# A change to a kernel

A Trainium2 kernel in raw Bass. Each change is traced through the code before it is run; then its result is given, and at the end why.

## The inputs

From the reference program:

~~~python
kernel_name = 'mk_gnn_ffn_d1_gnn_r8_0ffe34'
~~~

The reference program's inputs, by name, type and shape:

~~~text
x: float32 [6250, 256]
src: int32 [100000]
dst: int32 [100000]
L0_gnn_W: float32 [256, 256]
L0_gnn_att_src: float32 [8, 32]
L0_gnn_att_dst: float32 [8, 32]
L0_gnn_bias: float32 [256]
L0_gnn_ln_scale: float32 [256]
L0_gnn_ln_bias: float32 [256]
L0_ffn_W_gat: float32 [256, 16]
L0_ffn_att_src: float32 [4, 4]
L0_ffn_att_dst: float32 [4, 4]
L0_ffn_b_gat: float32 [16]
L0_ffn_ln_gamma: float32 [16]
L0_ffn_ln_beta: float32 [16]
L0_ffn_W1: float32 [4, 256, 512]
L0_ffn_b1: float32 [4, 512]
L0_ffn_W2: float32 [4, 512, 256]
L0_ffn_b2: float32 [4, 256]
L0_ffn_edge_index: int32 [2, 131072]
~~~

## The kernel

This version passes the check below. Parts that the changes do not touch are left out, as marked.

~~~python
import concourse.bass as bass
from concourse import mybir
from contextlib import ExitStack
N = 6250
T = 49
NP = T * 128
D = 256
BLK = 128
CH = 4
NSL = 4
CG = 8
HB = 512
# ... lines 13 to 16 left out
class Tick:
    def __init__(self, sem):
        self.sem, self.n = sem, 0
    def one(self):
        self.n += 1
        return self.sem, 1
    def now(self):
        return self.sem, self.n
class Graph:
    pass
def build(nc, x_d, src_d, dst_d, W_d, as_d, ad_d, bias_d, lns_d, lnb_d, Wg_d, gas_d, gad_d, bg_d, gam_d, bet_d,
          W1_d, b1_d, W2_d, b2_d, ei_d, out_d):
    f32, i32, u32, i16, u16, f16, b16 = (mybir.dt.float32, mybir.dt.int32, mybir.dt.uint32, mybir.dt.int16, mybir.dt.uint16,
# ... lines 30 to 34 left out
    with ctx:
        def sb(name, shape, dt=f32):
            return ctx.enter_context(nc.sbuf_tensor(name, shape, dt))
# ... lines 38 to 41 left out
        def sems(names):
            return [sem(n) for n in names.split()]
        flags = sb("flags", [1, 16], i32)
        g1, g2 = Graph(), Graph()
        g1.n, g1.E, g1.J, g1.H, g1.C = 1, 100000, 782, 8, 32
        g2.n, g2.E, g2.J, g2.H, g2.C = 2, 131072, 1024, 4, 4
        for q in (g1, g2):
# ... lines 49 to 55 left out
            q.table = nc.dram_tensor(f"table{q.n}", (NP, q.P), f32).ap()
# ... lines 57 to 66 left out
        J1, K1, NC1 = g1.J, g1.K, g1.NCH
# ... lines 68 to 72 left out
        g1.idx = idx1f[:, 0:NC1].bitcast(u32)
        g2.idx = sb("idx2", [128, NC2], u32)
# ... lines 75 to 79 left out
        x_f = sb("x_sb", [128, T * D])
        x_sb = x_f[:, :].rearrange("p (t d) -> p t d", d=D)
        acc1 = big[:, :].rearrange("p (t r) -> p t r", r=g1.R)
        acc2f = sb("acc2", [128, (T + 1) * g2.AR])
        acc2 = acc2f[:, :].rearrange("p (t r) -> p t r", r=g2.AR)
        xT = acc1
        early = sb("early", [128, 4608])
        Wt = early[:, 0:512].rearrange("p (k d) -> p k d", k=2)
        attB = early[:, 512:1024].rearrange("p (k d) -> p k d", k=2)
        fold = early[:, 1024:1536].rearrange("p (k d) -> p k d", k=2)
        xn = early[:, 1536:2048].rearrange("p (k d) -> p k d", k=2)
        xTb = early[:, 2048:2560].rearrange("p (s k n) -> p s k n", s=2, k=2)
# ... lines 92 to 97 stand in the diff
        b2B = sb("b2B", [128, 4, D])
        b1c = sb("b1c", [128, 4, 4])
        iota = sb("iota", [128, 128])
        ident = sb("ident", [128, 128])
        ident16 = sb("ident16", [128, 128], b16)
# ... lines 103 to 105 left out
        rmask = sb("rmask", [128, 1])
        epsc = sb("epsc", [128, 1])
        iota16 = sb("iota16", [128, NC2], f16)
        cnt, tot, pre, nch, dd, off = (sb(n, [128, T]) for n in ("cnt", "tot", "pre", "nch", "dd", "off"))
        junk = sb("junk", [128, 2 * T])
# ... lines 111 to 118 left out
        mv1 = sb("mv1", [128, T, 2])
        rs1 = sb("rs1", [128, T])
# ... lines 121 to 127 stand in the diff
        Sall = sb("Sall", [128, 3072])
        Sb = Sall[:, 0:2048].rearrange("p (s c n) -> p s c n", s=NSL, c=CH)
# ... lines 130 to 132 left out
        ST1 = STb[:, :].bitcast(b16).rearrange("p (s c n) -> p s c n", s=2, c=CG)
        G1 = Gb[:, :, :, :].rearrange("p s c r -> p (s c r)").rearrange("p (s c r) -> p s c r", s=2, c=CG)
        tab31f = early[:, 0:1200].bitcast(b16)
# ... lines 136 to 139 left out
        bst = Sall[:, 392:392 + 6 * T].rearrange("p (t w) -> p t w", w=6)
# ... lines 141 to 147 left out
        pbank = [pb(f"pb{i}", [128, 512]) for i in range(8)]
# ... lines 149 to 191 left out
        tabw = g2.dl[:, 600:984].bitcast(b16).rearrange("p (s n) -> p s n", s=2)
# ... lines 193 to 201 left out
        l_e1, l_e2, l_x, l_w, l_row, l_blk, l_tm1, l_tml1, l_tm2, l_tml2 = sems(
            "l_e1 l_e2 l_x l_w l_row l_blk l_tm1 l_tml1 l_tm2 l_tml2")
# ... lines 204 to 210 stand in the diff
        xs = {n: sem("x_" + n) for n in ("v", "p", "z", "m", "go_p", "end_p")}
        l_g = sems("l_g0 l_g1")
        l_d1, s_dlT, v_oT, p_tp, a_w32, p_ad, v_z, a_ex, v_msg, p_sum, v_add = sems(
            "l_d1 s_dlT v_oT p_tp a_w32 p_ad v_z a_ex v_msg p_sum v_add")
        l_dr = sems("l_dr0 l_dr1")
        s_bF, v_mk, p_mk, s_dg, p_tot2, s_tm2, s_tails, s_base, p_ps, v_pk = sems(
# ... lines 217 to 223 stand in the diff
        tail2 = dict(zip(names2.split(), sems(" ".join(n + "z" for n in names2.split()))))
        main2["l_g"], tail2["l_g"] = sems("l_gg0 l_gg1 l_gg2"), sems("l_gz0 l_gz1 l_gz2")
        main2["l_dr"], tail2["l_dr"] = sems("l_dq0 l_dq1"), sems("l_dz0 l_dz1")
        p_d2, a_d2, l_d2 = sems("p_d2 a_d2 l_d2")
        l_w1, l_y = sems("l_w10 l_w11"), sems("l_y0 l_y1 l_y2")
        p_up, a_gel, p_dn, v_y = sems("p_up a_gel p_dn v_y")
        s_sc, a_sc, v_out, l_o = sems("s_sc a_sc v_out l_o")
        l_yr = sems("l_yr0 l_yr1 l_yr2 l_yr3 l_yr4 l_yr5")
        DONE2 = SECT[0] * W2
        def sort_order():
            yield 2000, [("keys",)]
# ... lines 235 to 294 left out
        for bi, (_, gi) in enumerate(blk):
# ... lines 296 to 306 left out
        def sp_tile_map(sp, q, made, value, lt, ll):
            sp.wait_ge(made, value)
            for w in range(2):
                for k in range(q.K):
                    sp.dma_start(q.tm_d[(w * q.K + k) * 128:(w * q.K + k + 1) * 128].rearrange("(p o) -> p o", o=1),
                                 tci[:, w, k:k + 1]).then_inc(lt, 16)
            sp.wait_ge(lt, 16 * 2 * q.K)
            sp.dma_start(q.tm, q.tm_d.rearrange("(a n) -> a n", a=1)).then_inc(ll, 16)
        def sp_ffn(sp, op):
            if op[0] == "weights":
                ei = op[1]
                s = ei % 2
                if ei >= 2:
# ... lines 320 to 329 stand in the diff
                sp.dma_start(W2s[:, s, :, :], W2_d[ei].rearrange("(f p) d -> p f d", p=128)).then_inc(l_w1[s], 16)
            if op[0] == "down":
                _, bi, j = op
# ... lines 333 to 358 left out
        def sync_program(sp):
# ... lines 360 to 421 left out
            for k in range(4):
                sp.dma_start(x_sb[:, 12 * k:12 * k + 12, :], xv[:, 12 * k:12 * k + 12, :]).then_inc(l_x2[k], 16)
            sp.wait_ge(s_xz, 1)
            sp.dma_start(x_sb[0:N - 48 * 128, 48, :], x_d[48 * 128:N, :]).then_inc(l_x2[4], 16)
# ... lines 426 to 435 stand in the diff
            sp.wait_ge(l_d2, 32)
            for step in ffn_steps[0:PRE2]:
                for op in step:
                    sp_ffn(sp, op)
            sp_edges2(sp, main2, 0, SECT[0], 0, True)
            reg = sp.alloc_register("sp_tail")
            for n in range(NSEC):
                sp.wait_ge(s_tails, NSEC)
                sp.load([reg], flags[0:1, 4 + n:5 + n])
                with sp.If_ne(reg, 0):
                    sp.wait_ge(main2["v_ad"], DONE2)
# ... lines 447 to 481 left out
        def g_true_peaks(g, q, flagged, ready):
            reg = g.alloc_register(f"g_peak{q.n}")
            rows = (big if q.n == 1 else early)[:, 0:q.NCH * q.H].rearrange("p (c h) -> p c h", h=q.H)
            g.wait_ge(s_flag, flagged)
            g.load([reg], flags[0:1, q.n:q.n + 1])
            with g.If_ne(reg, 0):
                g.wait_ge(s_ready, ready)
                g.wait_ge(l_ta[q.n - 1], 16)
                for c in range(q.NCH):
                    g.indirect_dma_start(out=rows[:, c, :], out_offset=None, in_=q.asrc,
                                         in_offset=bass.IndirectOffsetOnAxis(ap=q.idx[:, c:c + 1], axis=0)).then_inc(
                        l_tg[q.n - 1], 16)
            g.free_register(reg)
# ... lines 495 to 500 stand in the diff
                    c = i * W2 + k
                    g.indirect_dma_start(out=Gt2[s][:, k, :], out_offset=None, in_=g2.table,
                                         in_offset=bass.IndirectOffsetOnAxis(ap=g2.idx[:, c:c + 1], axis=0)).then_inc(m["l_g"][s], 16)
        def pool_program(g):
            imp = dict(allow_small_or_imprecise_dtypes=True)
            g.iota(iota[:, :], [[1, 128]], base=0, channel_multiplier=0, **imp).then_inc(s_c, 1)
            g.iota(pidx[:, :], [[128, 9]], base=0, channel_multiplier=1, **imp).then_inc(s_c, 1)
# ... lines 508 to 514 stand in the diff
            g.affine_select(out=rmask[:, :], in_=ones[:, 0:1], compare_op=ALU.is_gt, fill=0.0, base=N - 48 * 128,
                            pattern=[[0, 1]], channel_multiplier=-1).then_inc(s_c, 1)
# ... lines 517 to 525 left out
            with g.If_ne(reg, 0):
# ... lines 527 to 529 left out
                for j in range(J1):
                    g.indirect_dma_start(out=slots1, out_offset=bass.IndirectOffsetOnAxis(ap=bI1.bitcast(u32)[:, j:j + 1], axis=0),
                                         in_=payu[:, j, :], in_offset=None, bounds_check=BLK * NC1 - 1,
# ... lines 533 to 536 left out
            g.wait_ge(l_h[0], 16 * 25)
            g.wait_ge(l_h[1], 16 * 24)
            for i in range(NG1):
                for k in range(CG):
                    c = i * CG + k
                    if i >= 2 and k % 4 == 0:
# ... lines 543 to 553 stand in the diff
                g.wait_ge(s_tails, NSEC)
                g.load([reg], flags[0:1, 4 + n:5 + n])
                with g.If_ne(reg, 0):
                    g.wait_ge(main2["v_ad"], DONE2)
                    g_edges2(g, tail2, SECT[n], SECT[n + 1], SECT[0])
            g.free_register(reg)
        def a_features(a, q, i, m, rs, nb):
            if i < T:
# ... lines 562 to 572 stand in the diff
                if m2 >= 2:
                    a.wait_ge(l_h[m2 % 2], 16 * (m2 // 2))
                a.copy(hrow[:, m2 % 2, 0:q.R], pbank[2 + m2 % 2][:, 0:q.R]).then_inc(a_hc, 1)
        def a_sort(a, op):
            if op[0] == "onehots":
# ... lines 578 to 583 left out
                a.activation(Ad[n], iota16[:, 0:128], ACT.Abs, scale=-1.0, bias=laneF[:, j:j + 1]).then_inc(a_av, 1)
                a.wait_ge(a_av, 2 * j + 1)
                a.activation(Av[n], Ad[n], ACT.Relu, scale=nuF[:, j:j + 1], bias=uF[:, j:j + 1]).then_inc(a_av, 1)
        def a_ffn(a, op):
            if op[0] == "up" and op[3] == 1:
                _, bi, f, _ = op
# ... lines 590 to 594 left out
                a.activation(hh[:, bi % 2, f, 0:nt * 128], pbank[b][:, 0:nt * 128], ACT.Gelu,
                             bias=b1c[:, ei, f:f + 1]).then_inc(a_gel, 1)
        def a_edges2(a, m, lo, hi, base, fill, tag):
# ... lines 598 to 611 left out
            for i in range(lo, hi + 2):
                for u in range(4):
                    if u == 0 and lo <= i - 1 < hi:
                        r = i - 1 - base
                        a.wait_ge(m["v_z"], 4 * r + 4)
                        a.activation(Gt2[(i - 1) % 3][:, :, 16:20], z2[(i - 1) % 2], ACT.Exp).then_inc(m["a_ex"], 1)
# ... lines 618 to 623 left out
                            nf += 1
# ... lines 625 to 631 stand in the diff
            for i in range(T + 2):
                a_features(a, g1, i, i, rs1, nb1)
            for i in range(NG1 + 1):
                if i >= 1:
                    e = i - 1
                    a.wait_ge(v_z, 4 * e + 4)
                    a.activation(G1[:, e % 2, :, 256:264], z1b[:, e % 2, :, :], ACT.Exp).then_inc(a_ex, 1)
                if i < NG1:
# ... lines 640 to 642 left out
                    a.copy(S1[:, i % 2, :, :].rearrange("p c n -> p (c n)"), pbank[0][:, :].bitcast(b16)).then_inc(a_w32, 1)
# ... lines 644 to 646 left out
            for h, (kn, rows) in enumerate(((4, 128), (4, 128), (1, NC2 - 1024))):
# ... lines 648 to 679 stand in the diff
            for step in ffn_steps[0:PRE2]:
                for op in step:
                    a_ffn(a, op)
            a.wait_ge(s_tab, 2)
            a.wait_ge(l_tml2, 16)
            a_edges2(a, main2, 0, SECT[0], 0, True, "b")
            reg = a.alloc_register("a_tail")
            for n in range(NSEC):
                a.wait_ge(s_tails, NSEC)
                a.load([reg], flags[0:1, 4 + n:5 + n])
                with a.If_ne(reg, 0):
                    a.wait_ge(main2["v_ad"], DONE2)
# ... lines 692 to 694 left out
            for n in range(1, LATE_OPS + 1):
                if n == LATE_SQRT:
                    a.wait_ge(s_sc, 1)
                    a.activation(late_ct, late_ct, ACT.Sqrt, scale=1.0 / 16, bias=epsc[:, :]).then_inc(a_sc, 1)
                if n == LATE_EXP:
                    a.wait_ge(s_sc, 2)
                    a.activation(late_r1, late_r1, ACT.Exp).then_inc(a_sc, 1)
# ... lines 702 to 704 left out
                at += 2
# ... lines 706 to 712 stand in the diff
        sq = late2[:, 0:784].rearrange("p (t c) -> p t c", t=T)
        sc4 = late2[:, 784:980].rearrange("p (t c) -> p t c", t=T)
# ... lines 715 to 759 stand in the diff
        def p_peaks(pe, q, n):
            H = q.H
            pe.wait_ge(s_pk, 2 * n + 1)
            pe.transpose(pbank[4][0:2 * H, 0:128], small[:, 0:2 * H], ident[:, :]).then_inc(p_pk, 1)
            pe.wait_ge(s_pk, 2 * n + 2)
            pe.matmul(pbank[4][:, 128:128 + 2 * H], ones[0:2 * H, :], small[0:2 * H, 0:2 * H], start=True, stop=True).then_inc(p_pk, 1)
        def peak_views(q):
            H = q.H
            return (Sb[:, 0, 1, 0:1], Sb[:, 0, 1, 8:8 + H],
                    (big if q.n == 1 else early)[:, 0:q.NCH * H].rearrange("p (c h) -> p c h", h=H), Sb[:, 1, 0, :],
                    Sb[:, 2:4, :, :].rearrange("p s c n -> p (s c n)")[:, 0:H * 128].rearrange("p (h n) -> p h n", n=128))
        def p_true_peaks(pe, q, flagged, ready):
            H = q.H
            xd, xr, rows, Z, ZH = peak_views(q)
# ... lines 774 to 817 left out
        def p_ffn(pe, op):
            if op[0] == "up":
                _, bi, f, k = op
# ... lines 821 to 832 left out
            if op[0] == "down":
                _, bi, j = op
# ... lines 835 to 844 left out
        def p_edges2(pe, m, lo, hi, base, fill):
# ... lines 846 to 857 left out
            for i in range(lo, hi + 2):
                for u in range(4):
                    for k in range(CH):
# ... lines 861 to 874 left out
                        if fill:
                            for op in ffn_at(nf):
# ... lines 877 to 883 stand in the diff
            pe.matmul(pbank[2][:, 0:1], ones[:, :], small[:, 0:1], start=True, stop=True).then_inc(p_flag, 1)
            pe.wait_ge(s_flag, 1)
            for i in range(T + 1):
                p_features(pe, g1, Wx1, i, i)
            p_peaks(pe, g1, 0)
            for n, (b, w) in enumerate(((5, 0), (6, 1))):
                z3 = (tmp(4, f32, 896) if w == 0 else tmp(3, f32, 896)).rearrange("p (k n) -> p k n", n=128)
                for h, k0 in enumerate((0, 4)):
                    kn = min(4, K1 - k0)
                    pe.wait_ge(s_map, 1 if n == 0 and h == 0 else 1 + 2 * n + h)
                    for k in range(kn):
                        t = pe.transpose(pbank[b][:, k * 128:k * 128 + 128], z3[:, k0 + k, :], ident[:, :])
# ... lines 896 to 899 left out
            for i in range(NG1 + 1):
# ... lines 901 to 917 left out
                for k in range(CG):
                    c = (i - 1) * CG + k
                    if c >= 0:
# ... lines 921 to 923 left out
                        if c >= 3:
                            pe.wait_ge(v_add, c - 2)
# ... lines 926 to 932 left out
            for k in range(K2):
                n = min(128, NC2 - 128 * k)
# ... lines 935 to 944 stand in the diff
            pe.wait_ge(s_start2, 1)
# ... lines 946 to 948 left out
            p_edges2(pe, main2, 0, SECT[0], 0, True)
            reg = pe.alloc_register("p_tail")
            for n in range(NSEC):
                pe.wait_ge(s_tails, NSEC)
                pe.load([reg], flags[0:1, 4 + n:5 + n])
                with pe.If_ne(reg, 0):
                    pe.wait_ge(main2["v_ad"], DONE2)
# ... lines 956 to 960 left out
        def vector_program(v):
# ... lines 962 to 995 left out
            v.memset(tmp(0, i32), 0).then_inc(s_stage, 1)
# ... lines 997 to 1003 stand in the diff
            v.tensor_copy(bF1, bI1).then_inc(*c.one())
# ... lines 1005 to 1075 left out
            for i in range(T + 2):
                if 0 <= i - 1 < T:
                    m1 = i - 1
# ... lines 1079 to 1082 left out
                if 0 <= i - 2 < T:
                    m2 = i - 2
# ... lines 1085 to 1141 left out
            def rows(i):
# ... lines 1143 to 1185 left out
            for n in range(NC1 - LAG, NC1):
# ... lines 1187 to 1189 left out
            rec = Sall[:, 0:392].rearrange("p (t h) -> p t h", h=8)
            v.memset(x_sb[:, T - 1, :], 0.0).then_inc(s_xz, 1)
            v.wait_ge(v_add, NC1)
            v.tensor_scalar(rec[:, :, :], acc1[:, 0:T, 256:264], 1e-16, None, ALU.add).then_inc(*c.one())
# ... lines 1194 to 1276 stand in the diff
            v.wait_ge(s_ready, 2)
            v_true_peaks(v, g2, True)
            finish_shift(v, c, g2)
            tab2 = g2.tab[:, 0:T * 8].rearrange("p (t w) -> p t w", t=T)
            zo = small4[:, :].rearrange("p (t h) -> p t h", h=4)
            v.tensor_tensor(zo, acc2[:, 0:T, 16:20], tab2[:, :, 0:4], ALU.add).then_inc(*c.one())
# ... lines 1283 to 1285 left out
            v.tensor_tensor(zo, zo, tab2[:, :, 4:8], ALU.subtract).then_inc(s_self, 1)
# ... lines 1287 to 1316 left out
            def col(ap, n):
                return ap.unsqueeze(2).broadcast_to([128, T, n])
            r1, m1, ct = late_r1, late_m1, late_ct
# ... lines 1320 to 1419 left out
        def rstd(v, c, mv, rs, nb, lo, hi, n):
            v.wait_ge(a_rs, n)
            v.reciprocal(rs[:, lo:hi], rs[:, lo:hi]).then_inc(*c.one())
            v.wait_ge(*c.now())
            v.scalar_tensor_tensor(nb[:, lo:hi], mv[:, lo:hi, 0], -1.0, rs[:, lo:hi], ALU.mult, ALU.mult).then_inc(s_nb, 1)
# ... lines 1425 to 1465 left out
        def shift_table(v, c, q, n):
            H = q.H
# ... lines 1468 to 1488 left out
        def finish_shift(v, c, q):
            H = q.H
# ... lines 1491 to 1508 left out
        def v_true_peaks(v, q, own):
            H = q.H
            xd, xr, rows, Z, ZH = peak_views(q)
# ... lines 1512 to 1517 left out
            with v.If_ne(reg, 0):
# ... lines 1519 to 1527 left out
                with v.Fori(0, q.NCH) as i:
# ... lines 1529 to 1544 left out
                    o = q.tab[:, bass.ds(v.snap(rt, min_val=0, max_val=T * 2 * H) + H, H)]
# ... lines 1546 to 1548 left out
                    for n in ("v", "p", "z", "m", "end_p"):
                        v.sem_clear(xs[n])
# ... lines 1551 to 1560 stand in the diff
                v.tensor_tensor(sel2, ident2, ident[:, 64:64 + T], ALU.add).then_inc(*c.one())
                v.memset(pos2, float(2 ** 26)).then_inc(*c.one())
# ... lines 1563 to 1705 left out
            if op[0] == "decode":
                w, step = op[1], op[2]
                R, E, M, L, A, Q = (t.bitcast(i32) for t in dcd)
# ... lines 1709 to 1759 left out
        def v_ffn(v, op):
            if op[0] == "down":
                _, bi, j = op
# ... lines 1763 to 1769 left out
        def v_edges2(v, m, lo, hi, base, fill, tag):
# ... lines 1771 to 1780 left out
            def rows(i, h):
# ... lines 1782 to 1863 left out
        def _(e):
            sync_program(e)
        @block.scalar
        def _(e):
            scalar_program(e)
        @block.vector
        def _(e):
            vector_program(e)
        @block.tensor
        def _(e):
            tensor_program(e)
        @block.gpsimd
        def _(e):
# ... lines 1877 to 1880 left out
def kernel(**inputs):
# ... lines 1882 to 1887 left out
    for name in _INS:
        a = _np.ascontiguousarray(inputs[name])
        arrays[f"in_{name}_dram"] = a
        args.append(nc.dram_tensor(f"in_{name}_dram", a.shape, _mybir.dt.from_np(a.dtype), kind="ExternalInput").ap())
    args.append(nc.dram_tensor("out_0_dram", (N, D), _mybir.dt.float32, kind="ExternalOutput").ap())
# ... lines 1893 to 1895 left out
~~~

## The check

Each version is built for the chip and then run in the instruction-level simulator with its race detector on. The run must end, and the outputs must be finite and agree with the reference within bounds. A version can fail by a data race, a semaphore race, a deadlock, NaN or inf, wrong values, a read of memory that it has not written, or a refusal by the build. The simulator fills memory that was never written with NaN and refuses most reads of bytes that still belong to an earlier tile.

## Change 1, to the kernel above

~~~diff
--- before.py
+++ after.py
@@ -92,6 +92,12 @@
         hrow = early[:, 2560:3088].rearrange("p (s r) -> p s r", s=2)
         Wx1 = early[:, 3088:3632].rearrange("p (k d) -> p k d", k=2)
         biasB, lnsB, lnbB = early[:, 3632:3888], early[:, 3888:4144], early[:, 4144:4400]
+        me, mr, mx = (early[:, 768 * n:768 * n + 768].rearrange("p (s d) -> p s d", s=3) for n in range(3))
+        mx3 = early[:, 2304:2816].rearrange("p (s d) -> p s d", s=2)
+        hrow2 = early[:, 2816:3328].rearrange("p (s t r) -> p s t r", s=2, t=8)
+        bias3, lnb3 = early[:, 4400:4528].bitcast(b16), early[:, 3632:3760].bitcast(b16)
+        b3rest, b3part = early[:, 2048:2304], early[:, 2304:2432].bitcast(b16)
+        ones16 = sb("ones16", [128, 128], b16)
         Wx2 = sb("Wx2", [128, 2, 24])
         gatB = sb("gatB", [128, 2, 16])
         gB = sb("gB", [128, 3, 16])
@@ -121,7 +127,6 @@
         mv2 = sb("mv2", [128, T, 2])
         rs2 = sb("rs2", [128, T])
         nb1 = sb("nb1", [128, T])
-        nb2 = sb("nb2", [128, T])
         asall = sb("asall", [128, T, 8])
         mv3, rs3, nb3 = mv1, rs1, nb1
         Gb = sb("Gb", [128, NSL, CH, g1.R])
@@ -204,7 +209,7 @@
         l_h = sems("l_h0 l_h1")
         s_c, s_v, s_stage, s_cnt, p_tot, s_pair, p_flag, s_flag, s_fold = sems(
             "s_c s_v s_stage s_cnt p_tot s_pair p_flag s_flag s_fold")
-        a_rs, s_mv, s_nb, a_xn, p_tr, v_xT, a_xT, p_ft, a_hc, v_tw = sems("a_rs s_mv s_nb a_xn p_tr v_xT a_xT p_ft a_hc v_tw")
+        a_rs, s_mv, s_nb, a_xn, p_tr, v_xT, p_ft, a_hc, v_tw = sems("a_rs s_mv s_nb a_xn p_tr v_xT p_ft a_hc v_tw")
         s_pk, p_pk, s_map, p_map, s_ready, s_tab = sems("s_pk p_pk s_map p_map s_ready s_tab")
         l_fu, l_su, l_ru, l_tmu, l_tmlu, s_fu, s_pu, s_tu = sems("l_fu l_su l_ru l_tmu l_tmlu s_fu s_pu s_tu")
         l_ta, l_tg = sems("l_ta1 l_ta2"), sems("l_tg1 l_tg2")
@@ -217,7 +222,7 @@
             "s_bF v_mk p_mk s_dg p_tot2 s_tm2 s_tails s_base p_ps v_pk")
         s_lane, v_bv, a_av, p_pl, s_idx2 = sems("s_lane v_bv a_av p_pl s_idx2")
         l_x2 = sems("l_x2_0 l_x2_1 l_x2_2 l_x2_3 l_x2_4")
-        s_xz, a_x1, v_f, a_eu, v_st, a_ln, v_l, s_raw = sems("s_xz a_x1 v_f a_eu v_st a_ln v_l s_raw")
+        s_xz, v_mid, a_mid, p_mid, g_mid, s_g, s_raw = sems("s_xz v_mid a_mid p_mid g_mid s_g s_raw")
         s_self, a_self, s_start2 = sems("s_self a_self s_start2")
         names2 = "v_st v_oh a_tw p_ad v_z a_ex v_ms p_sm v_wh v_ad"
         main2 = dict(zip(names2.split(), sems(" ".join(n + "2" for n in names2.split()))))
@@ -320,10 +325,10 @@
                     sp.wait_ge(p_up, 4 * 13 * (ei - 1))
                 else:
                     sp.wait_ge(s_tab, 2)
-                    sp.wait_ge(a_hc, 2 * T)
-                    sp.wait_ge(p_ft, 2 * T)
-                    sp.wait_ge(l_h[0], 16 * 49)
-                    sp.wait_ge(l_h[1], 16 * 49)
+                    sp.wait_ge(a_mid, len(mid_a))
+                    sp.wait_ge(p_mid, len(mid_p))
+                    sp.wait_ge(l_h[0], 16 * 29)
+                    sp.wait_ge(l_h[1], 16 * 28)
                 sp.dma_start(W1s[:, s, :, :], W1_d[ei].rearrange("(k p) f -> p k f", p=128)).then_inc(l_w1[s], 16)
                 if ei >= 2:
                     sp.wait_ge(p_dn, last_down[13 * (ei - 1) - 1] + 1)
@@ -426,10 +431,11 @@
             sp.wait_ge(a_d2, 3)
             sp.dma_start(dlT2_d[0:1024, :].rearrange("(k p) n -> p k n", p=128), dlT2[:, 0:8, :]).then_inc(l_d2, 16)
             sp.dma_start(dlT2_d[1024:NC2, :], dlT2[0:NC2 - 1024, 8, :]).then_inc(l_d2, 16)
-            for i in range(T):
-                m = T + i
-                sp.wait_ge(a_hc, m + 1)
-                sp.dma_start(g2.table[128 * i:128 * i + 128, :], hrow[:, m % 2, 0:g2.P]).then_inc(l_h[m % 2], 16)
+            for g in range(len(GE)):
+                n = GE[g] - GL[g] + 1
+                sp.wait_ge(a_mid, a_at[("hc", g)])
+                sp.dma_start(g2.table[128 * GL[g]:128 * GE[g] + 128, :].rearrange("(t p) r -> p t r", p=128),
+                             hrow2[:, g % 2, 0:n, :]).then_inc(l_h[g % 2], 16)
             sp_true_peaks(sp, g2, 3, 1 + 1)
             sp_ffn(sp, ("weights", 0))
             sp_ffn(sp, ("weights", 1))
@@ -495,6 +501,9 @@
         def g_edges2(g, m, lo, hi, base):
             for i in range(lo, hi):
                 s, r = i % 3, i - base
+                if m is main2 and i == 2:
+                    g.wait_ge(s_tab, 2)
+                    g.wait_ge(s_start2, 1)
                 if r >= 3:
                     g.wait_ge(m["v_ms"], 6 * (r - 2))
                 for k in range(W2):
@@ -508,7 +517,8 @@
             g.iota(iota16[:, :], [[1, NC2]], base=0, channel_multiplier=0, **imp).then_inc(s_c, 1)
             g.memset(ones[:, :], 1.0).then_inc(s_c, 1)
             g.memset(epsc[:, :], 1e-5).then_inc(s_c, 1)
-            g.wait_ge(s_c, 4)
+            g.memset(ones16[:, :], 1.0).then_inc(s_c, 1)
+            g.wait_ge(s_c, 6)
             for out, op in ((ident, ALU.is_equal), (tri, ALU.is_gt), (ident16, ALU.is_equal)):
                 g.affine_select(out=out[:, :], in_=ones[:, :], compare_op=op, fill=0.0, base=0, pattern=[[1, 128]],
                                 channel_multiplier=-1).then_inc(s_c, 1)
@@ -543,11 +553,31 @@
                         g.wait_ge(p_sum, (i - 2) * CG + k + 4)
                     g.indirect_dma_start(out=G1[:, i % 2, k, :], out_offset=None, in_=g1.table,
                                          in_offset=bass.IndirectOffsetOnAxis(ap=g1.idx[:, c:c + 1], axis=0)).then_inc(l_g[i % 2], 16)
+            gc = Tick(s_g)
+            for kind, n in mid_g:
+                mv, rs = (mv2, rs2) if kind == "p2" else (mv3, rs3)
+                o = slice(GL[n], GE[n] + 1)
+                t, t2 = (junk[:, GL[n]:GE[n] + 1], off) if kind == "p2" else (junk[:, T + GL[n]:T + GE[n] + 1], dd)
+                g.wait_ge(a_mid, a_at[("ex" + kind[1], n)])
+                g.tensor_tensor(t, rs[:, o], rs[:, o], ALU.mult).then_inc(*gc.one())
+                g.wait_ge(*gc.now())
+                g.tensor_scalar(t2[:, o], mv[:, o, 1], 1e-5, -0.5, ALU.add, ALU.mult).then_inc(*gc.one())
+                g.wait_ge(*gc.now())
+                g.tensor_tensor(t, t, t2[:, o], ALU.mult).then_inc(*gc.one())
+                g.wait_ge(*gc.now())
+                g.tensor_scalar(t, t, 1.5, None, ALU.add).then_inc(*gc.one())
+                g.wait_ge(*gc.now())
+                if kind == "p2":
+                    g.tensor_tensor(rs[:, o], rs[:, o], t, ALU.mult).then_inc(g_mid, 1)
+                else:
+                    g.tensor_tensor(rs[:, o], rs[:, o], t, ALU.mult).then_inc(*gc.one())
+                    g.wait_ge(*gc.now())
+                    g.tensor_scalar(t, mv[:, o, 0], -1.0, None, ALU.mult).then_inc(*gc.one())
+                    g.wait_ge(*gc.now())
+                    g.tensor_tensor(nb3[:, o], t, rs[:, o], ALU.mult).then_inc(g_mid, 1)
             g_true_peaks(g, g2, 3, 2)
-            g.wait_ge(s_tab, 2)
-            g.wait_ge(s_start2, 1)
-            g.wait_ge(l_h[0], 16 * 49)
-            g.wait_ge(l_h[1], 16 * 49)
+            g.wait_ge(l_h[0], 16 * 29)
+            g.wait_ge(l_h[1], 16 * 28)
             g_edges2(g, main2, 0, SECT[0], 0)
             reg = g.alloc_register("g_tail")
             for n in range(NSEC):
@@ -562,11 +592,6 @@
                 if m >= 2:
                     a.wait_ge(p_tr, m - 1)
                 a.activation(xn[:, i % 2, :], x_sb[:, i, :], ACT.Identity, scale=rs[:, i:i + 1], bias=nb[:, i:i + 1]).then_inc(a_xn, 1)
-            if q is g2 and 0 <= i - 1 < T:
-                m1 = m - 1
-                a.wait_ge(p_tr, m1 + 1)
-                a.copy(xT[:, i - 1, 0:256].rearrange("p (k n) -> p k n", k=2),
-                       pbank[m1 % 2][:, 0:256].rearrange("p (k n) -> p k n", k=2)).then_inc(a_xT, 1)
             if 0 <= i - 2 < T:
                 m2 = m - 2
                 a.wait_ge(p_ft, m2 + 1)
@@ -625,7 +650,7 @@
             for r in regs:
                 a.free_register(r)
         def scalar_program(a):
-            a.wait_ge(s_c, 9)
+            a.wait_ge(s_c, 10)
             a.wait_ge(s_mv, 1)
             a.activation(rs1[:, 0:T], mv1[:, 0:T, 1], ACT.Sqrt, bias=epsc[:, :]).then_inc(a_rs, 1)
             a.wait_ge(s_nb, 1)
@@ -648,32 +673,40 @@
                 a.wait_ge(p_d2, h + 1)
                 a.copy(dlT2[0:rows, 4 * h:4 * h + kn, :].rearrange("p k n -> p (k n)"),
                        pbank[5 + h][0:rows, 0:128 * kn]).then_inc(a_d2, 1)
-            for i in range(T + 2):
-                if i < T:
+            for kind, i in mid_a:
+                u, g = acc1[:, i, 0:256], i
+                if kind == "a1":
                     a.wait_ge(l_x2[i // 12], 16)
+                    if i >= 3:
+                        a.wait_ge(p_mid, p_at[("A", i - 3)])
+                    a.activation(mx[:, i % 3, :], x_sb[:, i, :], ACT.Identity, scale=rs1[:, i:i + 1], bias=nb1[:, i:i + 1]).then_inc(a_mid, 1)
+                if kind == "e":
+                    a.wait_ge(v_mid, v_at[("u", i)])
+                    a.activation(me[:, i % 3, :], u, ACT.Exp).then_inc(a_mid, 1)
+                if kind == "r":
+                    a.wait_ge(v_mid, v_at[("u", i)])
+                    a.activation(mr[:, i % 3, :], u, ACT.Relu).then_inc(a_mid, 1)
+                if kind in ("ln2", "ln3"):
+                    mv, rs, last = (mv2, rs2, "ag") if kind == "ln2" else (mv3, rs3, "g3")
+                    a.wait_ge(v_mid, v_at[(last, GE[g])])
+                    a.activation(rs[:, GL[g]:GE[g] + 1], mv[:, GL[g]:GE[g] + 1, 1], ACT.Ln, bias=epsc[:, :]).then_inc(a_mid, 1)
+                if kind in ("ex2", "ex3"):
+                    rs = (rs2 if kind == "ex2" else rs3)[:, GL[g]:GE[g] + 1]
+                    a.wait_ge(a_mid, a_at[("ln" + kind[2], g)])
+                    a.activation(rs, rs, ACT.Exp, scale=-0.5).then_inc(a_mid, 1)
+                if kind == "f1":
+                    a.wait_ge(g_mid, g_at[("p3", group_of(i))])
                     if i >= 2:
-                        a.wait_ge(v_f, 5 * (i - 2) + 3)
-                    a.activation(xn[:, i % 2, :], x_sb[:, i, :], ACT.Identity, scale=rs1[:, i:i + 1],
-                                 bias=nb1[:, i:i + 1]).then_inc(a_x1, 1)
-                    a.wait_ge(v_f, v_f_at("u", i))
-                    a.activation(fold[:, i % 2, :], acc1[:, i, 0:256], ACT.Exp).then_inc(a_eu, 1)
-            a.wait_ge(s_mv, 2)
-            a.activation(rs2[:, 0:T], mv2[:, 0:T, 1], ACT.Sqrt, bias=epsc[:, :]).then_inc(a_rs, 1)
-            a.wait_ge(s_nb, 2)
-            for i in range(T + BT + 3):
-                if i < T:
-                    u = acc1[:, i, 0:256]
-                    a.activation(u, u, ACT.Identity, scale=rs2[:, i:i + 1], bias=nb2[:, i:i + 1]).then_inc(a_ln, 1)
-                if 0 <= i - 1 < T and ((i - 1) % BT == BT - 1 or i == T):
-                    g = (i - 1) // BT
-                    lo = g * BT
-                    a.wait_ge(s_mv, 3 + g)
-                    a.activation(rs3[:, lo:i], mv3[:, lo:i, 1], ACT.Sqrt, bias=epsc[:, :]).then_inc(a_rs, 1)
-                if i > BT:
-                    n = i - BT - 1
-                    if n < T and n % BT == 0:
-                        a.wait_ge(s_nb, 3 + n // BT)
-                    a_features(a, g2, n, T + n, rs3, nb3)
+                        a.wait_ge(p_mid, p_at[("tr", i - 2)])
+                    a.activation(mx3[:, i % 2, :], x_sb[:, i, :], ACT.Identity, scale=rs3[:, i:i + 1], bias=nb3[:, i:i + 1]).then_inc(a_mid, 1)
+                if kind == "xt":
+                    a.wait_ge(p_mid, p_at[("tr", i)])
+                    a.copy(xT[:, i, 0:256], pbank[i % 2][:, 0:256]).then_inc(a_mid, 1)
+                if kind == "hc":
+                    a.wait_ge(p_mid, p_at[("ft", GE[g])])
+                    if g >= 2:
+                        a.wait_ge(l_h[g % 2], 16 * (25 - g % 2 + g // 2))
+                    a.copy(hrow2[:, g % 2, 0:GE[g] - GL[g] + 1, 0:20], mid_F(g)[:, :, 0:20]).then_inc(a_mid, 1)
             a.wait_ge(s_self, 1)
             a.activation(acc2[:, 0:T, 16:20], small4[:, :].rearrange("p (t h) -> p t h", h=4), ACT.Exp).then_inc(a_self, 1)
             a.wait_ge(s_start2, 1)
@@ -706,7 +739,6 @@
             for step in ffn_steps[at:]:
                 for op in step:
                     a_ffn(a, op)
-        BT = 7
         LATE_OPS, LATE_SQRT, LATE_EXP = 50, 12, 47
         late2 = Sall
         hk = late2[:, 1472:2256].rearrange("p (t c) -> p t c", t=T)
@@ -715,45 +747,85 @@
         late_r1 = late2[:, 980:1176].rearrange("p (t c) -> p t c", t=T)
         gate = late2[:, 1176:1372].rearrange("p (t c) -> p t c", t=T)
         late_m1, late_ct = late2[:, 1372:1421], late2[:, 1421:1470]
-        def fin_order():
-            for i in range(T + 2):
-                rows = [[("n", i), ("b", i), ("u", i)] if i < T else [], [("e", i - 1), ("s", i - 1)] if 0 <= i - 1 < T else [],
-                        [("st",  i - 2), None, ("ag", i - 2)] if 0 <= i - 2 < T else []]
-                for k in range(3):
-                    for r in rows:
-                        if k < len(r) and r[k]:
-                            yield r[k]
-        fin = list(fin_order())
-        fin_at, nf_ = {}, 0
-        for op in fin:
-            if op[0] in ("n", "b", "u", "e", "s"):
-                nf_ += 1
-                fin_at[op] = nf_
-        def v_f_at(kind, i):
-            return fin_at[(kind, i)]
+        GE = [7, 15, 23, 31, 39, 45, 47, 48]
+        GL = [0] + [e + 1 for e in GE[:-1]]
+        def group_of(i):
+            return next(g for g, e in enumerate(GE) if i <= e)
+        def mid_order():
+            vo, ao, po, go = [], [], [], []
+            ready2, ready3, l_next, t_next, f_next, x_next, b_next = -1, -1, 0, 0, 0, 0, 0
+            late, late2, late3 = [], [], []
+            for k in range(200):
+                row = [[], [], []]
+                if k < T:
+                    row[0] = [("n", k), ("u", k)]
+                if 0 <= k - 2 < T:
+                    row[1] = [("s", k - 2), ("st", k - 2), ("ag", k - 2)]
+                lt = [i for i in range(l_next, min(l_next + (1 if k < T + 2 else 2), T)) if group_of(i) <= ready2]
+                tt = list(range(t_next, l_next))[:2]
+                l_next += len(lt)
+                t_next += len(tt)
+                third = [("l0", i) for i in lt], [("l1", i) for i in lt], [("t3", i) for i in tt], [("g3", i) for i in tt]
+                vo += row[0][0:1] + row[1][0:1] + third[0] + row[0][1:2] + row[1][1:2] + third[1] + third[2] + row[1][2:3] + third[3]
+                for _, i in third[1]:
+                    if i == T - 1:
+                        vo.append(("mk", i))
+                ft = [i for i in range(f_next, min(f_next + (1 if k < T + 2 else 2), T)) if group_of(i) <= ready3]
+                xt = list(range(x_next, f_next))
+                f_next += len(ft)
+                x_next += len(xt)
+                for i in range(0 if k == 0 else k + 2, min(k + 3, T)):
+                    ao.append(("a1", i))
+                    po.append(("A", i))
+                bt = list(range(b_next, min(l_next + 2, T)))
+                b_next += len(bt)
+                if k < T:
+                    ao += [("e", k), ("r", k)]
+                ao += [("f1", i) for i in ft] + [("xt", i) for i in xt]
+                po += [("B", i) for i in bt] + [("tr", i) for i in ft] + [("ft", i) for i in xt]
+                for n, g in [x for x in late if x[0] == k]:
+                    ao.append(("hc", g))
+                for n, g in [x for x in late if x[0] == k - 1]:
+                    vo += [("ev", g), ("et", g)]
+                late += [(k + 2, group_of(i)) for i in xt if i in GE]
+                if k - 2 in GE:
+                    ao += [("ln2", group_of(k - 2)), ("ex2", group_of(k - 2))]
+                    go.append(("p2", group_of(k - 2)))
+                    late2.append((k + 1, group_of(k - 2)))
+                for i in tt:
+                    if i in GE:
+                        ao += [("ln3", group_of(i)), ("ex3", group_of(i))]
+                        go.append(("p3", group_of(i)))
+                        late3.append((k + 1, group_of(i)))
+                ready2 = max([ready2] + [g for n, g in late2 if n == k])
+                ready3 = max([ready3] + [g for n, g in late3 if n == k])
+                if x_next == T and all(x[0] < k for x in late):
+                    return vo, ao, po, go
+        mid_v, mid_a, mid_p, mid_g = mid_order()
+        v_at, a_at, p_at, g_at = ({op: n + 1 for n, op in enumerate(o)} for o in (mid_v, mid_a, mid_p, mid_g))
+        def mid_A(i):
+            return pbank[5 + i % 2][:, 0:256]
+        def mid_B(i):
+            return pbank[(7, 4)[i % 2]][:, 0:256]
+        def mid_F(g):
+            return pbank[2 + g % 2][:, 0:24 * (GE[g] - GL[g] + 1)].rearrange("p (t c) -> p t c", c=24)
         def p_features(pe, q, Wx, i, m):
             M = q.F + 2 * q.H
             if i < T:
                 pe.wait_ge(a_xn, m + 1)
                 if m >= 2:
-                    if m - 2 < T:
-                        pe.wait_ge(v_xT, m - 1)
-                    else:
-                        pe.wait_ge(a_xT, m - 1 - T)
+                    pe.wait_ge(v_xT, m - 1)
                 for k in range(2):
                     t = pe.transpose(pbank[m % 2][:, k * 128:k * 128 + 128], xn[:, i % 2, k * 128:k * 128 + 128], ident[:, :])
                 t.then_inc(p_tr, 1)
             if 0 <= i - 1 < T:
                 i1, m1 = i - 1, m - 1
-                if q is g1:
-                    pe.wait_ge(v_xT, m1 + 1)
-                    if m1 == 0:
-                        pe.wait_ge(s_fold, 1)
-                else:
-                    pe.wait_ge(a_xT, m1 + 1 - T)
+                pe.wait_ge(v_xT, m1 + 1)
+                if m1 == 0:
+                    pe.wait_ge(s_fold, 1)
                 if m1 >= 2:
                     pe.wait_ge(v_tw, m1 - 1)
-                col = xT[:, i1, 0:256].rearrange("p (k n) -> p k n", k=2) if q is g2 else xTb[:, i1 % 2, :, :]
+                col = xTb[:, i1 % 2, :, :]
                 for k in range(2):
                     t = pe.matmul(pbank[2 + m1 % 2][:, 0:M], col[:, k, :], Wx[:, k, :], start=k == 0, stop=k == 1)
                 t.then_inc(p_ft, 1)
@@ -877,7 +949,7 @@
                                 p_ffn(pe, op)
                             nf += 1
         def tensor_program(pe):
-            pe.wait_ge(s_c, 9)
+            pe.wait_ge(s_c, 10)
             pe.wait_ge(s_cnt, 1)
             pe.matmul(pbank[0][:, 0:T], ones[:, :], cnt[:, :], start=True, stop=True).then_inc(p_tot, 1)
             pe.matmul(pbank[1][:, 0:T], tri[:, :], cnt[:, :], start=True, stop=True).then_inc(p_tot, 1)
@@ -935,10 +1007,36 @@
                 t = pe.transpose(pbank[5 + k // 4][0:n, 128 * (k % 4):128 * (k % 4) + 128], g2.dl[:, 128 * k:128 * k + n], ident[:, :])
                 if k % 4 == 3 or k == K2 - 1:
                     t.then_inc(p_d2, 1)
-            for i in range(T + 1):
-                if i == 0:
-                    pe.wait_ge(v_add, NC1)
-                p_features(pe, g2, Wx2, i, T + i)
+            pe.wait_ge(a_d2, 3)
+            for kind, i in mid_p:
+                if kind == "A":
+                    pe.wait_ge(a_mid, a_at[("a1", i)])
+                    if i >= 2:
+                        pe.wait_ge(v_mid, v_at[("u", i - 2)])
+                    pe.matmul(mid_A(i), ident[:, :], mx[:, i % 3, :], start=True, stop=False)
+                    pe.matmul(mid_A(i), ones16[:, :], bias3, start=False, stop=True).then_inc(p_mid, 1)
+                if kind == "B":
+                    pe.wait_ge(a_mid, a_at[("a1", i)])
+                    if i >= 2:
+                        pe.wait_ge(v_mid, v_at[("l1", i - 2)])
+                    pe.matmul(mid_B(i), ident[:, :], x_sb[:, i, :], start=True, stop=False)
+                    pe.matmul(mid_B(i), ones16[:, :], lnb3, start=False, stop=True).then_inc(p_mid, 1)
+                if kind == "tr":
+                    pe.wait_ge(a_mid, a_at[("f1", i)])
+                    if i >= 2:
+                        pe.wait_ge(a_mid, a_at[("xt", i - 2)])
+                    for k in range(2):
+                        t = pe.transpose(pbank[i % 2][:, k * 128:k * 128 + 128], mx3[:, i % 2, k * 128:k * 128 + 128], ident[:, :])
+                    t.then_inc(p_mid, 1)
+                if kind == "ft":
+                    g = group_of(i)
+                    pe.wait_ge(a_mid, a_at[("xt", i)])
+                    if i == GL[g] and g >= 2:
+                        pe.wait_ge(v_mid, v_at[("et", g - 2)])
+                        pe.wait_ge(a_mid, a_at[("hc", g - 2)])
+                    for k in range(2):
+                        t = pe.matmul(mid_F(g)[:, i - GL[g], :], xT[:, i, k * 128:k * 128 + 128], Wx2[:, k, :], start=k == 0, stop=k == 1)
+                    t.then_inc(p_mid, 1)
             p_peaks(pe, g2, 1)
             p_true_peaks(pe, g2, 3, 2)
             pe.wait_ge(s_tab, 2)
@@ -997,7 +1095,7 @@
             v.memset(tmp(1, i32), 8191).then_inc(s_stage, 1)
             v.memset(tmp(2, i32), 8191).then_inc(s_stage, 1)
             v.memset(x_sb[:, T - 1, :], 0.0).then_inc(s_stage, 1)
-            v.wait_ge(s_c, 9)
+            v.wait_ge(s_c, 10)
             v.wait_ge(l_e1, 96)
             v.tensor_scalar(bI1, dst1, 7, None, ALU.logical_shift_right).then_inc(*c.one())
             v.wait_ge(*c.now())
@@ -1194,83 +1292,47 @@
             v.wait_ge(*c.now())
             v.reciprocal(rec[:, :, :], rec[:, :, :]).then_inc(*c.one())
             v.wait_ge(*c.now())
-            for kind, i in fin:
-                s = i % 2
-                u = acc1[:, i, 0:256]
+            for kind, i in mid_v:
+                u, g = acc1[:, i, 0:256], i
                 if kind == "n":
                     uh = u.rearrange("p (h c) -> p h c", c=32)
-                    v.tensor_tensor(uh, uh, rec[:, i, :].unsqueeze(2).broadcast_to([128, 8, 32]), ALU.mult).then_inc(v_f, 1)
-                if kind == "b":
-                    v.wait_ge(v_f, fin_at[("n", i)])
-                    v.tensor_tensor(u, u, biasB, ALU.add).then_inc(v_f, 1)
+                    v.tensor_tensor(uh, uh, rec[:, i, :].unsqueeze(2).broadcast_to([128, 8, 32]), ALU.mult).then_inc(v_mid, 1)
                 if kind == "u":
-                    v.wait_ge(v_f, fin_at[("b", i)])
-                    v.wait_ge(a_x1, i + 1)
-                    v.tensor_tensor(u, u, xn[:, s, :], ALU.add).then_inc(v_f, 1)
-                if kind == "e":
-                    v.wait_ge(a_eu, i + 1)
-                    v.tensor_scalar(fold[:, s, :], fold[:, s, :], 1.0, -1.0, ALU.min, ALU.add).then_inc(v_f, 1)
+                    v.wait_ge(v_mid, v_at[("n", i)])
+                    v.wait_ge(p_mid, p_at[("A", i)])
+                    v.tensor_tensor(u, u, mid_A(i), ALU.add).then_inc(v_mid, 1)
                 if kind == "s":
-                    v.wait_ge(v_f, fin_at[("e", i)])
-                    v.scalar_tensor_tensor(u, u, 0.0, fold[:, s, :], ALU.max, ALU.add).then_inc(v_f, 1)
+                    v.wait_ge(a_mid, a_at[("r", i)])
+                    v.scalar_tensor_tensor(u, me[:, i % 3, :], 1.0, mr[:, i % 3, :], ALU.min, ALU.add).then_inc(v_mid, 1)
                 if kind == "st":
-                    v.wait_ge(v_f, fin_at[("s", i)])
-                    v.bn_stats(bst[:, i, :], u).then_inc(v_st, 1)
+                    v.wait_ge(v_mid, v_at[("s", i)])
+                    v.bn_stats(bst[:, i, :], u).then_inc(v_mid, 1)
                 if kind == "ag":
-                    v.wait_ge(v_st, i + 1)
-                    v.bn_aggr(mv2[:, i, :], bst[:, i, :]).then_inc(*((s_mv, 1) if i == T - 1 else c.one()))
-            rstd(v, c, mv2, rs2, nb2, 0, T, 2)
-            ln = [0]
-            lnd = {}
-            nst = 3
-            for i in range(T + BT + 3):
-                rows = []
-                if i < T:
-                    rows.append(("b", i))
-                if 0 <= i - 1 < T:
-                    rows.append(("c", i - 1))
-                for k in range(3):
-                    for what, n in rows:
-                        u = acc1[:, n, 0:256]
-                        if (what, k) == ("b", 0):
-                            v.wait_ge(a_ln, n + 1)
-                            v.tensor_tensor(u, u, lnsB, ALU.mult).then_inc(v_l, 1)
-                            ln[0] += 1
-                            lnd[(n, 0)] = ln[0]
-                        if (what, k) == ("b", 1):
-                            v.wait_ge(v_l, lnd[(n, 0)])
-                            v.tensor_tensor(u, u, lnbB, ALU.add).then_inc(v_l, 1)
-                            ln[0] += 1
-                            lnd[(n, 1)] = ln[0]
-                        if (what, k) == ("b", 2):
-                            v.wait_ge(v_l, lnd[(n, 1)])
-                            if n % 12 == 0:
-                                v.wait_ge(l_x2[n // 12], 16)
-                            v.tensor_tensor(x_sb[:, n, :], x_sb[:, n, :], u, ALU.add).then_inc(v_l, 1)
-                            ln[0] += 1
-                            lnd[(n, 2)] = ln[0]
-                        if (what, k) == ("c", 0):
-                            v.wait_ge(v_l, lnd[(n, 2)])
-                            if n == T - 1:
-                                v.tensor_scalar(x_sb[:, T - 1, :], x_sb[:, T - 1, :], rmask[:, :], None, ALU.mult).then_inc(v_l, 1)
-                                ln[0] += 1
-                                v.wait_ge(v_l, ln[0])
-                            v.bn_stats(bst[:, n, :], x_sb[:, n, :]).then_inc(v_st, 1)
-                        if (what, k) == ("c", 1):
-                            v.wait_ge(v_st, T + n + 1)
-                            last = n % BT == BT - 1 or n == T - 1
-                            v.bn_aggr(mv3[:, n, :], bst[:, n, :]).then_inc(*((s_mv, 1) if last else c.one()))
-                        if (what, k) == ("c", 2) and (n % BT == BT - 1 or n == T - 1):
-                            rstd(v, c, mv3, rs3, nb3, n // BT * BT, n + 1, nst)
-                            nst += 1
-                if i > BT:
-                    m2 = i - BT - 3
-                    if 0 <= m2 < T:
-                        b = 2 + (T + m2) % 2
-                        v.wait_ge(a_hc, T + m2 + 1)
-                        v.tensor_copy(acc2[:, m2, 0:20], pbank[b][:, 0:20]).then_inc(*c.one())
-                        v.tensor_copy(g2.tab[:, 8 * m2:8 * m2 + 4], pbank[b][:, 20:24]).then_inc(v_tw, 1)
-            v.wait_ge(v_tw, 2 * T)
+                    v.wait_ge(v_mid, v_at[("st", i)])
+                    v.bn_aggr(mv2[:, i, :], bst[:, i, :]).then_inc(v_mid, 1)
+                if kind == "l0":
+                    v.wait_ge(g_mid, g_at[("p2", group_of(i))])
+                    v.scalar_tensor_tensor(u, u, mv2[:, i, 0:1], lnsB, ALU.subtract, ALU.mult).then_inc(v_mid, 1)
+                if kind == "l1":
+                    v.wait_ge(v_mid, v_at[("l0", i)])
+                    v.wait_ge(p_mid, p_at[("B", i)])
+                    v.scalar_tensor_tensor(x_sb[:, i, :], u, rs2[:, i:i + 1], mid_B(i), ALU.mult, ALU.add).then_inc(v_mid, 1)
+                if kind == "mk":
+                    v.wait_ge(v_mid, v_at[("l1", i)])
+                    v.tensor_scalar(x_sb[:, i, :], x_sb[:, i, :], rmask[:, :], None, ALU.mult).then_inc(v_mid, 1)
+                if kind == "t3":
+                    v.wait_ge(v_mid, v_at[("mk" if i == T - 1 else "l1", i)])
+                    v.bn_stats(bst[:, i, :], x_sb[:, i, :]).then_inc(v_mid, 1)
+                if kind == "g3":
+                    v.wait_ge(v_mid, v_at[("t3", i)])
+                    v.bn_aggr(mv3[:, i, :], bst[:, i, :]).then_inc(v_mid, 1)
+                if kind == "ev":
+                    v.wait_ge(a_mid, a_at[("hc", g)])
+                    v.tensor_copy(acc2[:, GL[g]:GE[g] + 1, 0:20], mid_F(g)[:, :, 0:20]).then_inc(v_mid, 1)
+                if kind == "et":
+                    v.tensor_copy(g2.tab[:, 0:T * 8].rearrange("p (t w) -> p t w", w=8)[:, GL[g]:GE[g] + 1, 0:4],
+                                  mid_F(g)[:, :, 20:24]).then_inc(v_mid, 1)
+            v.wait_ge(v_mid, len(mid_v))
             v.tensor_copy(asall[:, :, 0:4], acc2[:, 0:T, 16:20]).then_inc(*c.one())
             v.wait_ge(*c.now())
             shift_table(v, c, g2, 1)
@@ -1551,10 +1613,27 @@
                     v.sem_inc(xs["go_p"], 1)
             v.free_register(rt)
             v.free_register(reg)
+        def three_parts(v, c, out, in_):
+            v.tensor_copy(b3part, in_).then_inc(*c.one())
+            v.wait_ge(*c.now())
+            v.tensor_tensor(b3rest, in_, b3part, ALU.subtract).then_inc(*c.one())
+            v.wait_ge(*c.now())
+            v.tensor_scalar(out, b3part, ident[:, 0:1], None, ALU.mult).then_inc(*c.one())
+            v.wait_ge(*c.now())
+            for n in (1, 2):
+                v.tensor_copy(b3part, b3rest).then_inc(*c.one())
+                v.wait_ge(*c.now())
+                v.scalar_tensor_tensor(out, b3part, ident[:, n:n + 1], out, ALU.mult, ALU.add).then_inc(*c.one())
+                if n == 1:
+                    v.tensor_tensor(b3rest, b3rest, b3part, ALU.subtract).then_inc(*c.one())
+                v.wait_ge(*c.now())
         def v_sort(v, c, op, tile_counts):
             ident2 = ident[:, 0:T]
             if op[0] == "keys":
                 v.wait_ge(v_tw, T)
+                v.wait_ge(p_ft, T)
+                three_parts(v, c, bias3, biasB)
+                three_parts(v, c, lnb3, lnbB)
                 v.memset(Z16, 0.0).then_inc(*c.one())
                 v.tensor_copy(tri16, tri[:, :]).then_inc(*c.one())
                 v.scalar_tensor_tensor(selq, ident2, 2048.0, ident[:, 64:64 + T], ALU.mult, ALU.add).then_inc(*c.one())
~~~

### Trace

1. Hunks in order.
   - Views: `me`, `mr`, `mx` (early 0:2304), `mx3` 2304:2816, `hrow2` 2816:3328, `bias3` 4400:4528, `lnb3` 3632:3760, `b3rest`/`b3part` 2048:2432. `ones16` is new and `nb2` is removed.
   - Semaphores: `v_mid`, `a_mid`, `p_mid`, `g_mid`, `s_g` replace `a_x1`, `v_f`, `a_eu` and others.
   - SP: weight waits change, and g2's table goes out in 8 grouped DMAs.
   - GpSimd: gathers 0 and 1 start earlier; the memset makes `s_c` reach 10; a Newton step is added.
   - ACT, PE and Vector walk `mid_a`, `mid_p`, `mid_v`; banks are A 5/6, B 7/4, transposes 0/1, F 2/3.
   - `three_parts` is added in `keys`.

2. Do the views fit? `hrow2` is 2*8*32 = 512 floats, ending at 3328. `bias3` is 128 words, or 256 bf16, ending at 4528 of 4608. `lnb3` lies over `biasB`, but `three_parts(v, c, bias3, biasB)` comes first and ends with a wait, and the second call reads `lnbB` at 4144. `lnsB` (3888:4144) stays whole. By raw tensor sizes SBUF grows by 256 - 196 = 60 bytes per partition; the total cannot be formed.

3. Constants. The increments are iota, pidx, iota16, ones, epsc, ones16 = 6, so `g.wait_ge(s_c, 6)` covers all. Three affine_selects and rmask give 10, and three engines wait for 10.

4. `three_parts`. b3part = bf16(in), rest = in - part, and column n of `ident` keeps part n on partition n. `ones16` times that sums three parts into every row, about fp32 accuracy. For n=1 two neighbours both read `b3part`, write different bytes, and a wait follows. `b3rest` and `b3part` lie on `xTb`; its PE readers are closed by `v.wait_ge(p_ft, T)`. The DMA wait for `biasB` is in lines left out.

5. `mid_order`, first trips. Vector: k=0 n0,u0; k=1 n1,u1; k=2 n2,s0,u2,st0,ag0. ACT: a1 0,1,2, e0, r0, then a1 3, e1, r1. PE: A0, A1, A2, B0, B1, then A3. A2 waits u0, u0 waits A0, and A0 waits a1(0). a1(3) waits A0. No cycle.

6. PE dropped `pe.wait_ge(v_add, NC1)`. Can B1 write bank 4 while Vector still reads the last graph-1 sums? In queue order A2 stands before B0 and B1, and A2 waits `v_at[("u", 0)]`, which Vector reaches only after `v.wait_ge(v_add, NC1)`. Banks 7 and 4 are therefore ordered. A0 and A1 use 5 and 6, where the dl transposes already stood before the old wait; ACT's copies out are covered by `pe.wait_ge(a_d2, 3)`.

7. Slot reuse. e(3) writes `me` slot 0 after u(3), which is behind s(0) in Vector's queue (s0 at k=2). Vector is strict FIFO and each increment is attached to its instruction, so v_mid at u(3) covers s(0). `mr` is the same. `mx` slot 0 is released by A(i-3). `mx3` is released by tr(i-2).

8. In-place u. s(i) overwrites u after waiting r(i), which follows e(i) on ACT. l0 to l1 waits through v_mid and B(i). `xT` overwrites u only after tr(i), behind f1, g p3, ln3, g3, t3 and l1, so that chain is closed. Row 48 goes through `mk` before t3.

9. Arithmetic. elu(u)+1 = min(exp u,1)+relu(u); layer norm removes the shift, since `mv2` is measured on that same value. l0 = (u-mean)*lns, l1 = that*rs2 + x + lnb. Newton: rs*(1.5 - 0.5*(var+eps)*rs²). Both are right.

10. Aliases `mv3, rs3, nb3 = mv1, rs1, nb1`. Is a1(i) still reading column i when ln3 rewrites it? g3(i) follows u(i), A(i) and a1(i), so that read has ended. Other columns are disjoint. `bst[:, i]` is rewritten by t3 after ag(i), through g_mid.

11. Middle trip, group 0 (0..7). ag(7) is at k=9; ACT adds ln2, ex2 at k=9; ready2 is set at k=10; l0(0) is at k=11. Its ACT prerequisites are at steps ≤9, which depend only on Vector steps ≤9. B(2) is scheduled at k=11 and waits l1(0), whose B(0) is already out. For a pair l, l+1, both B's were issued at an earlier step.

12. Late pairs. tr(i) waits xt(i-2), which waits tr(i-2), one step older. ft(48) waits hc(5) and et(5); those need only ft(45), earlier on PE, while ACT's xt(48) needs tr(48), also earlier. ft(46) waits et(4), which needs ft(39). No cycle appears. The generator returns only after every `ev`/`et` is queued.

13. F banks. Group width is at most 8*24 = 192 columns. A new `start=True` clears the bank's bits, but earlier tiles are finished sums and their data stays. hc waits ft(GE), `ev` waits hc, `et` follows, and F(g+2) waits for et and hc. ACT and Vector do not meet there.

14. `l_h`. Graph 1 leaves 25 and 24; eight groups add 4 each, giving 29 and 28 as awaited. hc(2) waits 16*26, hc(3) 16*25: each is exactly the prior DMA of that slot. The DMA sends columns 20:32, which hold old `hrow` and `Wx1` data; both were read in full for graph 1, so written. `g2.P` is defined in omitted lines; a width of 32 is what the view needs.

15. Early gathers. Slots 0 and 1 start without s_tab and s_start2. Table data is covered by the `l_h` waits. Where `Gt2` lies is left out, so overlap cannot be judged. GpSimd follows Vector's sort through a_mid ex waits, ordering `g2.idx` if Vector wrote it.

16. Operand rules. GpSimd touches only SBUF (junk, off, dd, mv, rs, nb). l1 and u take one PSUM input each. bf16 and fp32 matmuls each have matching operands and accumulate in fp32 PSUM. The SP weight waits use full mid_a and mid_p lengths, replacing a_hc and p_ft 2T. Remaining printed waits on a_hc and v_tw stay within T.

17. Weighing. No printed line gives a fault. The riskiest new access is B1's write to bank 4, closed by A2's wait on u0 ahead of it. The residual risk is the hidden placement of `Gt2` and the early load wait for `biasB`. The forecast is that the version passes.

Verdict before the run: it passes the check (chance of passing: 75 in 100).

### Result

The version passed the check. It also gave the right result on a Trainium2 chip.

## Why change 1 passed

A near version failed with a data race:

~~~text
PsumBankConflict: PSUM bank conflict (core 0): DVE READ(pb2) and the earlier Activation READ(pb2) both use PSUM bank 2, partitions 0-31, and nothing orders them: the earlier instruction is Activation instruction #2488 and engine DVE is only synchronized with Activation instructions through #2477.
Prior Instruction I-6338 : ACT TensorCopy wait:S[p_mid]>=70 out=[dt.float32@early_set+2816:[[4608, 128], [32, 8], [1, 20]]] in=[dt.float32@pb2_set:[[512, 128], [24, 8], [1, 20]]]  update:S[a_mid]++1
Current Instruction I-29398 : DVE TensorCopy wait:S[p_mid]>=70 out=[dt.float32@acc2_set:[[1200, 128], [24, 8], [1, 20]]] in=[dt.float32@pb2_set:[[512, 128], [24, 8], [1, 20]]]  update:S[v_mid]++1
~~~

From that version to this one:

~~~diff
--- before.py
+++ after.py
@@ -554,9 +554,9 @@
                     g.indirect_dma_start(out=G1[:, i % 2, k, :], out_offset=None, in_=g1.table,
                                          in_offset=bass.IndirectOffsetOnAxis(ap=g1.idx[:, c:c + 1], axis=0)).then_inc(l_g[i % 2], 16)
-            gc, t2 = Tick(s_g), off
+            gc = Tick(s_g)
             for kind, n in mid_g:
                 mv, rs = (mv2, rs2) if kind == "p2" else (mv3, rs3)
                 o = slice(GL[n], GE[n] + 1)
-                t = junk[:, 0:GE[n] - GL[n] + 1]
+                t, t2 = (junk[:, GL[n]:GE[n] + 1], off) if kind == "p2" else (junk[:, T + GL[n]:T + GE[n] + 1], dd)
                 g.wait_ge(a_mid, a_at[("ex" + kind[1], n)])
                 g.tensor_tensor(t, rs[:, o], rs[:, o], ALU.mult).then_inc(*gc.one())
@@ -786,4 +786,5 @@
                 for n, g in [x for x in late if x[0] == k]:
                     ao.append(("hc", g))
+                for n, g in [x for x in late if x[0] == k - 1]:
                     vo += [("ev", g), ("et", g)]
                 late += [(k + 2, group_of(i)) for i in xt if i in GE]
@@ -799,5 +800,5 @@
                 ready2 = max([ready2] + [g for n, g in late2 if n == k])
                 ready3 = max([ready3] + [g for n, g in late3 if n == k])
-                if x_next == T and all(x[0] <= k for x in late):
+                if x_next == T and all(x[0] < k for x in late):
                     return vo, ao, po, go
         mid_v, mid_a, mid_p, mid_g = mid_order()
@@ -1327,5 +1328,5 @@
                     v.bn_aggr(mv3[:, i, :], bst[:, i, :]).then_inc(v_mid, 1)
                 if kind == "ev":
-                    v.wait_ge(p_mid, p_at[("ft", GE[g])])
+                    v.wait_ge(a_mid, a_at[("hc", g)])
                     v.tensor_copy(acc2[:, GL[g]:GE[g] + 1, 0:20], mid_F(g)[:, :, 0:20]).then_inc(v_mid, 1)
                 if kind == "et":
~~~

The grouped features of graph 2 gather in `mid_F(g)`, PSUM bank 2 or 3. Two engines empty it: ScalarE in `hc` (columns 0:20 into `hrow2`) and VectorE in `ev` and `et`. Both need `ft` of the group's last tile, and with no wait between them nothing keeps their reads apart.

`v.wait_ge(a_mid, a_at[("hc", g)])` puts `ev` after `hc`; `et` follows `ev` in Vector's queue. In the other direction, PE opens group g+2 only after waits for both `et` and `hc` of group g.

The near version waited on `p_at[("ft", GE[g])]` in `ev`. Its message shows exactly this: the Activation copy I-6338 and the DVE copy I-29398 both wait `S[p_mid]>=70` and both read pb2. DVE was synchronised with Activation only through #2477, and the other read is #2488.

The rule comes from the message. The Trainium skill's PSUM page agrees: two engines on one bank and quadrant collide, reads against reads included, and colliding readers mostly get wrong data. The near version on a chip: not run.

The schedule also moves `ev` and `et` one trip after `hc` (`x[0] == k - 1`), and the return test `x[0] < k` keeps the last group's pair from being dropped.

The trace in hindsight. Step 13 decided it: "hc waits ft(GE), ev waits hc, et follows". That is the order which the near version lacked. Step 12 supports it by noting that the generator returns only after every `ev`/`et` is queued.

The recounts hold: 29 and 28 for `l_h`, 16*26 and 16*25 for `hc` 2 and 3, 192 columns at most, and 10 for `s_c`.

Step 17 named B1's write to bank 4 as the riskiest access. It is closed as step 6 says, but the access shown to fail is the shared read of F. The trace did not check the reuse of the GpSimd scratch views.

Steps 2, 4, 14 and 15 rest partly on left-out lines: the space total, the `biasB` load, `g2.P` and the place of `Gt2`. The passing run raised no fault on any of them.

To carry over. When a change lets ScalarE and VectorE both evacuate one PSUM bank after the same matmul, check that one waits for the other's read, not only for the matmul, and that the reordered schedule still issues the last group's reads.
